# A change to a kernel

A Trainium2 kernel in raw Bass. Each change is traced through the code before it is run; then its result is given, and at the end why.

## The inputs

From the reference program:

~~~python
kernel_name = 'mk_flamingo_gated_d4_seqx_r8_8a6472'
~~~

The reference program's inputs, by name, type and shape:

~~~text
x: float32 [4, 512, 128]
ctx_1024: float32 [4, 77, 128]
mask_BxSxS2_bk0: bool [4, 512, 77]
mask_Bx1x1xS2_bf1: bool [4, 1, 1, 77]
g_xattn: float32 [4]
g_ffn: float32 [4]
L0_xattn_Wq: float32 [128, 128]
L0_xattn_bq: float32 [128]
L0_xattn_Wk: float32 [128, 128]
L0_xattn_bk: float32 [128]
L0_xattn_Wv: float32 [128, 128]
L0_xattn_bv: float32 [128]
L0_xattn_Wo: float32 [128, 128]
L0_xattn_bo: float32 [128]
L0_ffn_router_w: float32 [128, 8]
L0_ffn_router_b: float32 [8]
L0_ffn_expert_w: float32 [8, 128, 128]
L0_ffn_expert_b: float32 [8, 128]
L1_xattn_Wq: float32 [128, 128]
L1_xattn_Wk: float32 [128, 128]
L1_xattn_Wv: float32 [128, 128]
L1_xattn_gq: float32 [128]
L1_xattn_bq: float32 [128]
L1_xattn_gk: float32 [128]
L1_xattn_bk: float32 [128]
L1_xattn_gv: float32 [128]
L1_xattn_bv: float32 [128]
L1_ffn_gate_w: float32 [8, 128]
L1_ffn_wg: float32 [8, 512, 128]
L1_ffn_bg: float32 [8, 512]
L1_ffn_wi: float32 [8, 512, 128]
L1_ffn_bi: float32 [8, 512]
L1_ffn_wo: float32 [8, 128, 512]
L1_ffn_bo: float32 [8, 128]
L2_xattn_Wq: float32 [128, 1024]
L2_xattn_bq: float32 [1024]
L2_xattn_Wk: float32 [128, 1024]
L2_xattn_bk: float32 [1024]
L2_xattn_Wv: float32 [128, 1024]
L2_xattn_bv: float32 [1024]
L2_xattn_Wo: float32 [1024, 128]
L2_xattn_bo: float32 [128]
L2_ffn_g1: float32 [128]
L2_ffn_Wq: float32 [128, 128]
L2_ffn_Wdkv: float32 [128, 64]
L2_ffn_Wuk: float32 [64, 128]
L2_ffn_Wuv: float32 [64, 128]
L2_ffn_Wo: float32 [128, 128]
L2_ffn_g2: float32 [128]
L2_ffn_gate_w: float32 [128, 8]
L2_ffn_w1: float32 [8, 128, 256]
L2_ffn_w2: float32 [8, 256, 128]
L3_xattn_w_q: float32 [128, 128]
L3_xattn_b_q: float32 [128]
L3_xattn_w_k: float32 [128, 128]
L3_xattn_b_k: float32 [128]
L3_xattn_w_v: float32 [128, 128]
L3_xattn_b_v: float32 [128]
L3_xattn_w_o: float32 [128, 128]
L3_xattn_b_o: float32 [128]
L3_ffn_Wp1: float32 [128, 128]
L3_ffn_bp1: float32 [128]
L3_ffn_Wp2: float32 [128, 8]
L3_ffn_bp2: float32 [8]
L3_ffn_W1: float32 [8, 128, 256]
L3_ffn_b1: float32 [8, 256]
L3_ffn_W2: float32 [8, 256, 128]
L3_ffn_b2: float32 [8, 128]
L3_ffn_Wo: float32 [128, 128]
L3_ffn_bo: float32 [128]
~~~

## The kernel

This version passes the check below. Parts that the changes do not touch are left out, as marked.

~~~python
import numpy as np
import concourse.bass as bass
from concourse import mybir
from contextlib import ExitStack
F32 = mybir.dt.float32
BF16 = mybir.dt.bfloat16
F16 = mybir.dt.float16
I32 = mybir.dt.int32
U8 = mybir.dt.uint8
ALU = mybir.AluOpType
ACT = mybir.ActivationFunctionType
AX = mybir.AxisListType
B, S, D = 4, 512, 128
KEYS = 77
H, HD = 16, 8
HD2 = 64
P = 128
TB = S // P
NT = B * TB
HK = H * KEYS
RG = 4
GK = H // RG * KEYS
CK = B * KEYS
NC = -(-HK // P)
LAST = HK - (NC - 1) * P
E = 8
HID1 = 512
HID2 = 256
# ... lines 29 to 36 stand in the diff
TOP1, TOP2, TOP2N = 8, 19, 18
RANKS = 17
# ... lines 39 to 41 left out
SLOTS = NT * P * K2 // P + E - 1
EXPERT = 2 * HID1 + 2 * J1 + HID1
GATED = 2 * HID1 + 2 * J1
# ... lines 45 to 49 left out
X0, F0, X1, F1, X2, MLA, MOE, X3, F3 = range(9)
KV1 = 2
ROUNDS = {X0: 1, F0: 1, X1: 2, F1: 1, X2: 1, MLA: 2, MOE: 1, X3: 1, F3: 1}
# ... lines 53 to 55 left out
ROUND0 = {s: before(ROUNDS, s, KV1) + (KV1 if s == X1 else 0) for s in range(9)}
TURN0 = {s: before(TURNED, s, KV1) + (KV1 if s == X1 else 0) for s in range(9)}
X_NEW = {X0: NT, F0: B + NT, X1: NT, F1: 2 * B, X2: NT, MLA: B, MOE: NT * E, X3: B + NT, F3: B}
XNEW0 = {s: 2 + sum(X_NEW[i] for i in range(s)) for s in range(10)}
# ... lines 60 to 62 left out
FOLD = {X0: 0, X1: 1, X3: 2}
WARM = {F1: 10, MLA: 18, MOE: 10, F3: 10}
# ... lines 65 to 71 stand in the diff
        self.n = k if g is None else g * u + k
        self.group = k // TB if g is None else (g + k // TB if u == TB else None)
    def slot(self, m):
        return self.k % m
def skewed_loop(eng, steps, total, unroll):
    deep = max(lag for _, lag in steps)
    turns = (total - deep) // unroll
    t = 0
    while t < total + deep:
        if t == deep and turns > 1:
            with eng.Fori(0, turns) as g:
                for i in range(unroll):
                    for f, lag in steps:
                        f(Tile(g, unroll, t + i - lag))
            t += turns * unroll
        else:
            for f, lag in steps:
                if 0 <= t - lag < total:
                    f(Tile(None, unroll, t - lag))
            t += 1
class Chain:
    def __init__(self, eng, sem, base=0):
        self.eng, self.sem, self.base, self.k = eng, sem, base, 0
    def link(self, ins):
        self.k += 1
        ins.then_inc(self.sem, 1)
        self.eng.wait_ge(self.sem, self.base + self.k)
GROUPS = {
    "a": [("ident", P), ("hm", H), ("hg", H // RG), ("desc", E), ("gates", 8), ("ctxT", CK),
          ("0wq", D), ("0wk", D), ("0wv", D), ("0wo", D), ("0b", 3), ("0bo", D)],
    "b": [("0we", E * D), ("0eb", D), ("0rw", E), ("0rb", E),
# ... lines 103 to 109 stand in the diff
PLACE = {}
WIDTH = {}
_at = 0
for _g, _items in GROUPS.items():
    _start = _at
    for _n, _w in _items:
        PLACE[_n] = (_at, _w)
# ... lines 117 to 123 stand in the diff
            return ctx.enter_context(nc.sbuf_tensor(name, shape, dt))
        def sem(name):
            return ctx.enter_context(nc.semaphore(name))
        W = sb("W", [P, PACKED])
        def w(name, rows=P):
            a, n = PLACE[name]
            return W[0:rows, a:a + n]
        x = sb("x", [P, NT, D])
        FT = sb("FT", [P, B * S])
# ... lines 133 to 139 stand in the diff
        VW = sb("VW", [P, B, NC, D])
        VBD = sb("VBD", [P, HK])
        att = sb("att", [P, 4, HK])
        PT = sb("PT", [P, 2, NC, P])
        C = sb("C", [P, B * HK])
        U = sb("U", [P, E * EXPERT])
        mask_u8 = sb("mask_u8", [P, NT * KEYS], U8)
# ... lines 147 to 153 stand in the diff
        ve = sb("ve", [P, NT])
        msq = sb("msq", [P, NT])
        rstd = sb("rstd", [P, NT])
        rrms = sb("rrms", [P, NT])
        minus_half = sb("minus_half", [P, TB])
# ... lines 159 to 167 stand in the diff
        chosen = sb("chosen", [P, B], I32)
        r_s = PT[:, 0, 0:TB, :]
        att_flat = att[:, :, :].rearrange("p a n -> p (a n)")
# ... lines 171 to 173 left out
        xn_at = (xn_s, PT[:, 1, 4:8, :])
# ... lines 175 to 187 left out
        KBD_flat = KBD[:, :, :].rearrange("p b n -> p (b n)")
        VW_flat = VW[:, :, :, :].rearrange("p b c n -> p (b c n)")
        xn1 = KBD_flat[:, 0:NT * ROW].rearrange("p (t d) -> p t d", d=ROW)
        PT_flat = PT[:, :, :, :].rearrange("p a c n -> p (a c n)")
# ... lines 192 to 211 left out
        src_row, dst_row, owner = (VBD[:, 704 + k * SLOTS:704 + (k + 1) * SLOTS].bitcast(I32) for k in range(3))
        W1M = U[:, 0:E * HID2].rearrange("p (e n) -> p e n", e=E)
# ... lines 214 to 231 stand in the diff
        sel = att[:, 0:2, 0:SEL]
        hh3 = att_flat[:, 2 * HK:2 * HK + 2 * J2 * S].rearrange("p (a f n) -> p a f n", a=2, f=J2)
        bo3 = att_flat[:, 2 * HK + 2 * J2 * S + 6 * B * E:2 * HK + 2 * J2 * S + 6 * B * E + D]
        G3 = att_flat[:, 2 * HK + 2 * J2 * S:2 * HK + 2 * J2 * S + 6 * B * E].rearrange("p (k b e) -> p k b e", k=6, e=E)
        wide = PT[:, :, 0:E, :]
# ... lines 237 to 243 stand in the diff
        s_stats, s_aggr, s_ve, s_rstd, s_xn = map(sem, ("stats_done", "aggregated", "var_eps", "rstd_done", "normed"))
        turned, turned_sb = sem("turned"), sem("turned_copied")
        x_new = sem("x_new")
# ... lines 247 to 253 left out
        kbd, vbd, vw_ps, vw_sb, vw_bo = map(sem, ("kbd_done", "vbd_done", "vw_ps", "vw_sb", "vw_bo"))
        fold_ps, fold_act, fold_dve = sem("fold_ps"), sem("fold_act"), sem("fold_dve")
# ... lines 256 to 268 stand in the diff
        h3_ps, h3_sb, r3_ps, r3_sb, o3_ps = map(sem, ("h3_ps", "h3_sb", "r3_ps", "r3_sb", "o3_ps"))
# ... lines 270 to 277 left out
        sent = [sem(f"sent{r}") for r in range(SENT)]
# ... lines 279 to 285 stand in the diff
            return LAYER[s] * NT
        def wait(eng, sm, value):
            if isinstance(value, int) and value <= 0:
                return
            eng.wait_ge(sm, value)
# ... lines 291 to 294 left out
        def tok(b, i, n=1):
            return bass.ds(b * TB + i, n)
        def cols(b, n=S):
            return bass.ds(b * n, n)
# ... lines 299 to 313 left out
        def folded(u):
            h, k = divmod(u, 3)
# ... lines 316 to 325 stand in the diff
        block = ctx.enter_context(nc.Block())
        @block.sync
        def _(sp):
            for sm, n in CREDITS:
                sp.sem_inc(sm, n)
            def load(dst, src, g):
                sp.dma_start(dst, src).then_inc(ld[g], 16)
# ... lines 333 to 343 left out
            sp.wait_ge(rows_set, 2)
            sp.dma_start(normed1.rearrange("(t p) d -> p t d", p=P), xn1[:, :, :]).then_inc(xn_out, 16)
            for r in range(SENT):
                sp.wait_ge(sent[r], 16 * len(range(r, SLOTS, SENT)))
            for b in range(B):
                for a in range(K2):
                    rows = bass.ds(a * NT * P + b * S, S)
                    sp.dma_start(back[a][:, b * TB:(b + 1) * TB, :],
# ... lines 352 to 359 stand in the diff
                sp.dma_start(out[b * S:(b + 1) * S, :].rearrange("(t p) d -> p t d", p=P),
                             x[:, b * TB:(b + 1) * TB, :]).then_inc(stored, 16)
            sp.wait_ge(stored, 16 * B)
        @block.tensor
        def _(pe):
            mm = pe.matmul
            ident = w("ident")
            pe.wait_ge(ld["a"], 16)
# ... lines 368 to 371 left out
            def turn(nth, rounds, rows=P, s=None, b=0):
# ... lines 373 to 375 left out
                bank = 7 if s is None else turn_bank(s, b)
# ... lines 377 to 380 left out
            def prepare(s, after):
                starts(pe, s)
                first = B if s == MLA else 0
# ... lines 384 to 477 left out
            def cross(s):
# ... lines 479 to 503 left out
                def turn_probs(t):
                    pe.wait_ge(probs, t.n + n0 + 3)
                    if isinstance(t.n, int) and t.n == 0 and s != X2:
                        pe.wait_ge(vw_sb, (FOLD[s] + 1) * B + 1)
                    for k in range(3):
                        pe.wait_ge(probsT, t.n * 3 + 3 * n0 + k + 1)
                        for c in range(4 * k, min(4 * k + 4, NC)):
                            m = P if c < NC - 1 else LAST
                            q = pe.transpose(ps[0:m, (3 if s == X2 else 4) + k, (c % 4) * P:(c % 4 + 1) * P],
                                             att[:, 2 + t.slot(2), c * P:c * P + m], ident)
                        q.then_inc(probsT_ps, 1)
                    if isinstance(t.n, int) and t.n == 0 and s in (X0, X3):
                        pe.wait_ge(vw_bo, {X0: 1, X3: 3}[s])
# ... lines 517 to 519 left out
                def product(t):
                    pe.wait_ge(x_new, t.n + XNEW0[s] + (B if s == X3 else 0) - (1 if s == X2 else 0))
# ... lines 522 to 531 left out
                    pe.wait_ge(vw_bo, 2)
# ... lines 533 to 539 stand in the diff
            def experts():
# ... lines 541 to 543 left out
                pe.wait_ge(x_new, x0)
                def chunk(c):
# ... lines 546 to 550 left out
                    def down(u):
                        e, j = divmod(u, J2)
                        pe.wait_ge(silu, c * units + UNIT0 + u + 1)
                        if j == 0:
                            pe.wait_ge(x_new, c * per + (e - 1) * TB + x0)
# ... lines 556 to 653 left out
            cross(X2)
# ... lines 655 to 722 stand in the diff
            keys_values(X3)
            def rotate(b):
# ... lines 725 to 727 left out
                mm(ps[:, 3 + b % 3, :], w("rot"), FT[:, b * S:(b + 1) * S], start=True, stop=True).then_inc(rot_ps, 1)
            def q3(b):
                turned_copied(X3, b)
                pe.wait_ge(q_sb, b + B)
                mm(ps[:, 6, :], w("3wq"), xnT_s[:, :], start=True, stop=True).then_inc(q_ps, 1)
# ... lines 733 to 766 left out
        def _(act):
# ... lines 768 to 770 left out
            def turned_copy(s, b, k, copies):
                act.wait_ge(turned, TURN0[s] + k * B + b + 2)
                for dst, scale, bias in copies:
                    if bias is not None:
                        t = go(dst, ps[:, turn_bank(s, b), :], ACT.Identity, scale=scale, bias=bias)
                    elif scale is not None:
                        t = go(dst, ps[:, turn_bank(s, b), :], ACT.Copy, scale=scale)
                    else:
                        t = go(dst, ps[:, turn_bank(s, b), :], ACT.Copy)
                t.then_inc(turned_sb, 1)
# ... lines 781 to 834 left out
                def exponent(t):
                    act.wait_ge(shifted, t.n + n0 + 2)
                    act.wait_ge(probsT_ps, t.n * 3 + 3 * n0 + 3)
                    go(att[:, 2 + t.slot(2), :], att[:, t.slot(2), :], ACT.Exp, scale=scale).then_inc(expd, 1)
# ... lines 839 to 883 left out
                def weigh(j):
                    act.wait_ge(out_ps, j + 1)
                    act.wait_ge(weight_set, j + 1)
                    if j >= SENT:
                        act.wait_ge(sent[j % SENT], 16 * (j // SENT))
                    go(result[:, j % SENT, :], ps[:, 6 + j % 2, 0:D], ACT.Copy, scale=weight[:, j % RING:j % RING + 1])\
                        .then_inc(out_sb, 1)
# ... lines 891 to 934 left out
            cross(X2, HD2 ** -0.5)
# ... lines 936 to 977 stand in the diff
            gate_exp(2, TOP1 + TOP2 + 12, G[:, 10, :, 0:1], G[:, 11, :, 0:1])
            hidden()
            keys_values(X3)
            for b in range(B):
                turned_copy(X3, b, 0, [(xnT_s[:, :], None, None)])
                act.wait_ge(q_ps, b + 2 * B + 1)
                go(FT[:, cols(b)], ps[:, 6, :], ACT.Identity, bias=w("3b")[:, 0:1]).then_inc(q_sb, 1)
# ... lines 985 to 991 left out
            go(hp_s[:, :], ps[:, 6, 0:B], ACT.Gelu, bias=w("bp1")).then_inc(pol_sb, 1)
# ... lines 993 to 999 left out
            def result3(t):
                act.wait_ge(r3_ps, t.n + 1)
                wait(act, o3_ps, t.n)
                go(r_s[:, :, :].rearrange("p i d -> p (i d)"), ps[:, 2, :], ACT.Identity,
                   bias=sel[:, t.slot(2), SEL - 1:SEL]).then_inc(r3_sb, 1)
            skewed_loop(act, [(gelu3, 0), (result3, 1)], B, 2)
        @block.gpsimd
        def _(pool):
# ... lines 1008 to 1052 left out
            def pick(j):
# ... lines 1054 to 1056 left out
                pool.indirect_dma_start(picked[:, j % RING, :], None, normed1,
                                        bass.IndirectOffsetOnAxis(src_row[:, j:j + 1], 0)).then_inc(got[j % RING], 16)
# ... lines 1059 to 1069 left out
            cross(X2)
            starts(pool, MLA)
# ... lines 1072 to 1086 stand in the diff
            for b in range(B):
                t = pool.tensor_scalar(heads(nb3[:, b, :]),
# ... lines 1089 to 1095 left out
        def _(dve):
            v = nc.vector
            tt, ts, stt = v.tensor_tensor, v.tensor_scalar, v.scalar_tensor_tensor
            def moments(n, src, b, rms=None, rows=P):
                counted = n - (B if n >= ROUND0[MLA] + B else 0)
                for i in range(TB):
                    v.bn_stats(stats[0:rows, b * TB + i, :], src(i)).then_inc(s_stats, 1)
# ... lines 1103 to 1106 left out
                at = slice(b * TB, (b + 1) * TB)
# ... lines 1108 to 1127 left out
            def rows_of(t, b):
                return lambda i: t[:, b * TB + i, :]
# ... lines 1130 to 1174 left out
                def largest(t):
                    if s in (X1, X2):
                        src = heads(att[:, t.slot(2), :])
                        dve.wait_ge(scores_read, t.n + (LAYER[s] - 1) * NT + 2)
                    else:
                        src = group_scores(s)
                        dve.wait_ge(scores, t.n + n0 + 3)
                        dve.wait_ge(expd, t.n + n0 + 1)
                    top = mx[:, t.slot(2), :]
                    if s not in (X1, X2):
                        top = top.rearrange("p (g h) -> p g h", g=RG)
                    v.tensor_reduce(top, src, AX.X, ALU.max).then_inc(rowmax, 1)
# ... lines 1187 to 1198 left out
                def invert(t):
                    dve.wait_ge(rowsum, t.n + n0 + 1)
                    dve.wait_ge(probs, t.n + n0 + 1)
                    v.reciprocal(ri[:, t.slot(2), :], rs[:, t.slot(2), :]).then_inc(recip, 1)
# ... lines 1203 to 1409 left out
            v.tensor_copy(identb[:, :], w("ident")).then_inc(bf_done, 1)
# ... lines 1411 to 1460 left out
            dve.wait_ge(ld["c"], 16)
# ... lines 1462 to 1466 left out
            starts(dve, X2)
# ... lines 1468 to 1474 stand in the diff
            dve.wait_ge(fold_dve, 3 * H // 2)
# ... lines 1476 to 1485 left out
            for b in range(B):
# ... lines 1487 to 1537 stand in the diff
            gate(MOE, 2, TOP1 + TOP2, None)
            experts()
            starts(dve, X3)
            dve.wait_ge(ld["e"], 16)
            dve.wait_ge(ld["m3"], 16)
            dve.wait_ge(ld["rope"], 16)
# ... lines 1544 to 1552 left out
            for b in range(B):
                xb, yb = x[:, tok(b, 0, TB), :], y[:, tok(b, 0, TB), :]
# ... lines 1555 to 1611 left out
def _pad(a):
    out = np.zeros((P, a.shape[1]), a.dtype)
    out[:a.shape[0]] = a
    return out
def _pack(i):
    f = np.float32
    ident = np.eye(P, dtype=f)
# ... lines 1619 to 1623 left out
    diag = np.where(np.arange(P)[None, :] > np.arange(P)[:, None], f(-1e30), f(0)).astype(f)
    two = lambda a: a.reshape(8, P, D).transpose(1, 0, 2).reshape(P, 8 * D)
    v = {
# ... lines 1627 to 1629 left out
        "desc": np.tile(np.arange(E, 0, -1, dtype=f), (P, 1)),
# ... lines 1631 to 1641 left out
        "lane": np.tile(np.arange(P, dtype=f), (P, 1)),
        "step": np.tile(np.arange(NT, dtype=f) * P, (P, 1)),
        "tile": np.tile(np.arange(SLOTS, dtype=f), (P, 1)),
        "order": np.tile(np.arange(K2 * NT, dtype=f) * P, (P, 1)),
        "row": np.arange(P, dtype=f)[:, None],
        "spare": -(K2 * NT * P + np.arange(SLOTS, dtype=f)[None, :] * P + np.arange(P, dtype=f)[:, None]),
        "again": np.tile((np.arange(E * NT) % NT > 0).astype(f), (P, 1)),
        "one": np.ones((P, 1), f),
# ... lines 1650 to 1656 stand in the diff
        "3b": np.stack([i["L3_xattn_b_q"], i["L3_xattn_b_k"], i["L3_xattn_b_v"]], 1),
# ... lines 1658 to 1661 left out
    order = [n for items in GROUPS.values() for n, _ in items]
# ... lines 1663 to 1668 stand in the diff
    theta = (np.arange(S, dtype=f)[:, None] / inv).astype(f)
    theta = np.tile(np.repeat(theta, 2, axis=1), (1, H)).T
    return np.ascontiguousarray(np.concatenate([np.cos(theta), np.sin(theta)], 1).astype(f))
def kernel(**inputs):
# ... lines 1673 to 1683 left out
    arrays = {
# ... lines 1685 to 1689 left out
        "moe": np.concatenate([i["L2_ffn_w1"].transpose(1, 0, 2).reshape(D, -1), down(i["L2_ffn_w2"])], 1),
# ... lines 1691 to 1696 stand in the diff
    }
    arrays = {f"in_{k}": np.ascontiguousarray(a) for k, a in arrays.items()}
    nc = _bacc.Bacc("TRN2", target_bir_lowering=False, num_devices=1)
    args = {k: nc.dram_tensor(k, a.shape, mybir.dt.from_np(a.dtype), kind="ExternalInput").ap()
            for k, a in arrays.items()}
# ... lines 1702 to 1708 stand in the diff
~~~

## The check

Each version is built for the chip and then run in the instruction-level simulator with its race detector on. The run must end, and the outputs must be finite and agree with the reference within bounds. A version can fail by a data race, a semaphore race, a deadlock, NaN or inf, wrong values, a read of memory that it has not written, or a refusal by the build. The simulator fills memory that was never written with NaN and refuses most reads of bytes that still belong to an earlier tile.

## Change 1, to the kernel above

~~~diff
--- before.py
+++ after.py
@@ -29,8 +29,6 @@
 J1, J2 = HID1 // P, HID2 // P
 LAT = 64
 VE = HD + 1
-PIECES = 3
-PSCALE = 1024.0
 BANK = 512
 NEG = -3.0e38
 SEL = HID2 + J2 + J2 * D + 1
@@ -65,7 +63,29 @@
 WARM_FOLD = 4
 EARLY = 3
 UNIT0 = 2
-BLOCKS = [(i, j) for i in range(TB) for j in range(i + 1)]
+UNITS, QUADS = 2 * B, 4 * B
+LEAD = 10
+WAYS = 4
+RINGS = 3
+PROB = 3 * S + P
+VROW = H * 2 * VE
+VCOLS = TB * VROW + 2 * (16 - VE)
+def four(k):
+    n, s = divmod(k, TB)
+    first = 2 * (s // 2)
+    return n, [(g, i) for i in (2 * (s % 2), 2 * (s % 2) + 1) for g in (first, first + 1)]
+def extra(k):
+    for name, every, offset, count in (("keys", 8, -16, UNITS), ("queries", 8, -14, UNITS), ("rows", 8, -13, UNITS),
+                                       ("values", 16, -11, B), ("turn", 8, -2, UNITS), ("out", 8, 15, UNITS),
+                                       ("mix", 16, 29, B), ("write", 16, 33, B)):
+        n, rest = divmod(k - offset, every)
+        if rest == 0 and 0 <= n < count:
+            return name, n
+    return None
+STEPS = range(-16, 16 * B + 18)
+EXTRAS = [extra(k) for k in STEPS if extra(k) is not None]
+NTH = {e: n for n, e in enumerate(EXTRAS)}
+READS = {e: sum(a != "write" for a, _ in EXTRAS[:n + 1]) for n, e in enumerate(EXTRAS)}
 class Tile:
     def __init__(self, g, u, k):
         self.k = k
@@ -103,7 +123,7 @@
           ("1wq", D), ("1wkv", 2 * D), ("1gb", 6), ("1gw", E), ("1bo", D), ("below", P), ("lane", P), ("step", NT), ("tile", SLOTS),
           ("order", K2 * NT), ("row", 1), ("spare", SLOTS), ("again", E * NT), ("one", 1)],
     "c": [("2wqT", 8 * D), ("2wk", 8 * D), ("2wv", 8 * D), ("2wo", 8 * D), ("2b", 24), ("2bo", D), ("2cm", KEYS)],
-    "d": [("mwq", D), ("mwd", LAT), ("mwuk", D), ("mwuv", D), ("mwo", D), ("mg", 2), ("mgw", E), ("mcm", P)],
+    "d": [("mwd", LAT), ("mwuv", D), ("mwo", D), ("mg", 2), ("mgw", E), ("mcm", P)],
     "e": [("3wq", D), ("3wk", D), ("3wv", D), ("3wo", D), ("3b", 3), ("3bo", D), ("rot", P),
           ("wp1", D), ("bp1", 1), ("wp2", E), ("bp2", E), ("3fwo", D), ("3fbo", D)],
 }
@@ -117,7 +137,7 @@
         _at += _w
     WIDTH[_g] = (_start, _at)
 PACKED = _at
-def build(nc, x_in, packed, w_ffn1, w_moe, w_ffn3, rope, mask1, mask3, normed1, sums1, out):
+def build(nc, x_in, packed, w_ffn1, w_moe, w_mla, w_ffn3, rope, mask1, mask3, normed1, sums1, out):
     ctx = ExitStack()
     with ctx:
         def sb(name, shape, dt=F32):
@@ -133,7 +153,6 @@
         xn_s = sb("xn_s", [P, TB, D])
         xnT_s = sb("xnT_s", [P, S])
         q1_s = sb("q1_s", [P, S])
-        oT_s = (q1_s, xnT_s)
         qs = sb("qs", [P, 2, P])
         KBD = sb("KBD", [P, B, HK])
         KBG = KBD[:, :, :].rearrange("p b n -> p (b n)")[:, 0:B * GK].rearrange("p (b n) -> p b n", b=B)
@@ -147,7 +166,6 @@
         mask3_u8 = sb("mask3_u8", [P, CK], U8)
         identb = sb("identb", [P, P], BF16)
         cmaskb = sb("cmaskb", [P, HK], BF16)
-        diagb = sb("diagb", [P, P], BF16)
         tg = sb("tg", [P, 8])
         stats = sb("stats", [P, NT, 6])
         mv = sb("mv", [P, NT, 2])
@@ -159,9 +177,7 @@
         mx = sb("mx", [P, 2, H])
         rs = sb("rs", [P, 2, H])
         ri = sb("ri", [P, 2, H])
-        negm = sb("negm", [P, 2, TB])
-        rec = sb("rec", [P, TB])
-        o_sum = sb("o_sum", [P, TB, VE])
+        rec = sb("rec", [P, TB, RG, 2])
         w_all = sb("w_all", [P, NT, E])
         w_c = sb("w_c", [P, TB, E])
         hp_s = sb("hp_s", [P, B])
@@ -214,18 +230,24 @@
         W2M = U[:, E * HID2:2 * E * HID2].rearrange("p (e j d) -> p e j d", e=E, d=D)
         W3F = U[:, 4096:4096 + E * SEL].rearrange("p (e n) -> p e n", e=E)
         mneg = C[:, 0:NT * KEYS].rearrange("p (t k) -> p t k", k=KEYS)
-        KT = C[:, 0:B * S]
-        VP = KBD[:, :, :].rearrange("p b n -> p (b n)")[:, 0:NT * H * PIECES * VE // 2].bitcast(BF16)\
-            .rearrange("p (t h c d) -> p t h c d", h=H, c=PIECES, d=VE)
-        v_rest = PT[:, 0, 0:4, :].rearrange("p c n -> p (c n)")
-        PH = PT[:, :, :, :].rearrange("p a c n -> p (a c n)").bitcast(F16)\
-            .rearrange("p (a l c n) -> p a l c n", a=2, l=2, n=P)
         rope_a, rope_b = PT[:, 0, 4:8, :].rearrange("p c n -> p (c n)"), PT[:, 1, 0:4, :].rearrange("p c n -> p (c n)")
         nb3 = C[:, 0:B * HK // 2].bitcast(BF16).rearrange("p (b n) -> p b n", b=B)
-        qh = VBD[:, 0:2 * S].rearrange("p (a n) -> p a n", a=2)
-        Pm = att[:, :, :].rearrange("p a n -> p (a n)")[:, 0:2 * TB * S].rearrange("p (a i n) -> p a i n", a=2, i=TB)
+        c_s = C[:, 0:B * S]
         o_s = C[:, B * S:2 * B * S].rearrange("p (t d) -> p t d", d=D)
-        c_s = C[:, B * S:2 * B * S]
+        oT_s = C[:, 2 * B * S:2 * B * S + S]
+        unused = (C[:, 2 * B * S + S:2 * B * S + S + S // 2].bitcast(BF16), U[:, 8192 + S:8192 + S + S // 2].bitcast(BF16))
+        keys = U[:, 4096:4096 + 4 * 2 * S].rearrange("p (u m n) -> p u m n", u=4, m=2)
+        oT = U[:, 8192:8192 + S]
+        w_q = U[:, 11264:11264 + 2 * P].rearrange("p (c n) -> p c n", c=2)
+        w_uk = U[0:LAT, 11264 + 2 * P:11264 + 4 * P].rearrange("p (c n) -> p c n", c=2)
+        key_rows = U[:, 11264 + 4 * P:11264 + 4 * P + 4]
+        qT = VBD[:, 0:2 * S].rearrange("p (u n) -> p u n", u=2)
+        qmT = (q1_s, xnT_s)
+        q_rows = xn_at
+        visible = cmaskb[:, 0:2 * S].bitcast(F32)
+        homes = [att_flat[:, 0:PROB], att_flat[:, PROB:2 * PROB]] + [VW_flat[:, k * PROB:(k + 1) * PROB] for k in range(3)] \
+            + [KBD_flat[:, 0:PROB], KBD_flat[:, PROB:2 * PROB], PT_flat[:, 0:PROB]]
+        held_at = (KBD_flat[:, 2 * PROB:2 * PROB + VCOLS], att_flat[:, 2 * PROB:2 * PROB + VCOLS])
         R0 = 12 * NT * E
         sg = att_flat[:, R0:R0 + 2 * S].rearrange("p (a n) -> p a n", a=2)
         hh = att_flat[:, R0 + 2 * S:R0 + 4 * S].rearrange("p (a n) -> p a n", a=2)
@@ -237,7 +259,7 @@
         hsum = PT[:, :, E, :]
         ps = ctx.enter_context(nc.psum_tensor("ps", [P, 8, BANK], F32))
         flat = ps[:, :, :].rearrange("p b n -> p (b n)")
-        ld = {g: sem(f"loaded_{g}") for g in list(GROUPS) + ["x", "f1", "moe", "f3", "rope", "m1", "m3"]}
+        ld = {g: sem(f"loaded_{g}") for g in list(GROUPS) + ["x", "f1", "moe", "mla", "f3", "rope", "m1", "m3"]}
         consts = sem("consts")
         tanh_done = sem("tanh_done")
         bf_done = sem("bf_done")
@@ -256,13 +278,10 @@
         staged, scores, scores_read, rowmax, shifted = map(sem, ("q_staged", "scores", "scores_read", "rowmax", "shifted"))
         expd, rowsum, recip, probs, probsT_ps, probsT, attn_out = map(
             sem, ("exp_done", "rowsum", "recip", "probs", "probsT_ps", "probsT", "attn_out"))
-        m_scores, m_rowmax, m_expd, m_probsT_ps, m_probsT, m_attn, m_rec, m_normed = map(
-            sem, ("m_scores", "m_rowmax", "m_expd", "m_probsT_ps", "m_probsT", "m_attn", "m_rec", "m_normed"))
-        ones_set, ot_ps, ot_sb, yo_ps = map(sem, ("ones_set", "ot_ps", "ot_sb", "yo_ps"))
-        head_q = sem("head_q")
-        m_high, m_summed = sem("m_high"), sem("m_summed")
-        v_chain, v_split = sem("v_chain"), sem("v_split")
-        mla_ps, v_ps, mla_sb = sem("mla_ps"), sem("v_ps"), sem("mla_sb")
+        mla_ps, mla_sb, zeros_set, ones_set, mask_set = map(sem, ("mla_ps", "mla_sb", "zeros_set", "ones_set", "mask_set"))
+        extra_ps, extra_read = sem("extra_ps"), sem("extra_read")
+        qk_ps, qk_max, kq_ps, kq_exp = map(sem, ("qk_ps", "qk_max", "kq_ps", "kq_exp"))
+        diag_set, pv_ps, oT_sb, m_rec = map(sem, ("diag_set", "pv_ps", "oT_sb", "m_rec"))
         e0_staged, e0_ps, e0_read, e0_summed = map(sem, ("e0_staged", "e0_ps", "e0_read", "e0_summed"))
         up_ps, silu, gated, down_ps = map(sem, ("up_ps", "silu", "gated", "down_ps"))
         pol, pol_sb, sel_done, sel_chain = sem("pol"), sem("pol_sb"), sem("sel_done"), sem("sel_chain")
@@ -279,7 +298,6 @@
         sum_made = sem("sum_made")
         summed = [sem(f"summed{b}") for b in range(B)]
         CREDITS = [(turned, 1), (turned_sb, 1), (vw_ps, 2), (vw_sb, 1), (e0_ps, 2), (e0_read, 2), (e0_summed, 2), (up_ps, 2), (silu, 2), (down_ps, 4),
-                   (m_expd, 4), (m_probsT, 3), (m_normed, 1), (m_summed, 1), (m_scores, 8), (m_probsT_ps, 6), (m_attn, 2),
                    (x_new, 2), (scores, 2), (scores_read, 1), (shifted, 1), (expd, 2), (probs, 2), (probsT_ps, 6),
                    (probsT, 3), (attn_out, 2)]
         def tiles_before(s):
@@ -316,10 +334,12 @@
             return (KBD[:, :, :], C[:, :].rearrange("p (b n) -> p b n", b=B), VWT)[k][:, :, h * KEYS:(h + 1) * KEYS]
         def attended(s, t):
             return ps[:, 6 + t.slot(2), 0:D] if s == X2 else ps[:, 7, t.slot(2) * D:(t.slot(2) + 1) * D]
-        def batch_and_head(t):
-            return t.n // H, t.n % H
-        def values_of(b, j, h):
-            return VP[:, tok(b, j), bass.ds(h, 1), :, :].rearrange("p t h c d -> p (t h c d)")
+        def put(name, n):
+            return NTH[name, n] + 1
+        def read(name, n):
+            return READS[name, n]
+        def probabilities(n, g):
+            return homes[4 * (n % 2) + g]
         def starts(eng, s):
             if s > X0:
                 eng.wait_ge(x_new, XNEW0[s])
@@ -352,8 +372,9 @@
                                  sums1[rows, :].rearrange("(t p) d -> p t d", p=P)).then_inc(summed[b], 16)
             sp.wait_ge(x_new, XNEW0[X2])
             load(U[:, 0:2 * E * HID2], w_moe, "moe")
+            load(U[:, 11264:11264 + 4 * P + 4], w_mla, "mla")
+            sp.wait_ge(x_new, XNEW0[MOE])
             load(U[:, 11264:11264 + 2 * S], rope, "rope")
-            sp.wait_ge(x_new, XNEW0[MLA])
             load(U[:, 4096:4096 + E * SEL], w_ffn3, "f3")
             for b in range(B):
                 sp.wait_ge(x_new, XNEW0[F3] + b + 1)
@@ -533,7 +554,7 @@
                 else:
                     pe.wait_ge(vw_sb, FOLD[s] * B + 3)
                 if s == X2:
-                    pe.wait_ge(bf_done, 3)
+                    pe.wait_ge(bf_done, 2)
                 if s == X3:
                     pe.wait_ge(nb_set, 1)
                 skewed_loop(pe, [(score, 0), (late_fold, 0), (product, 3), (turn_probs, 2)], NT, TB if s == X2 else NT)
@@ -655,68 +676,91 @@
             pe.wait_ge(ld["d"], 16)
             def latents(b):
                 turned_copied(MLA, b)
-                mm(ps[:, 6, :], w("mwq"), xnT_s[:, :], start=True, stop=True).then_inc(mla_ps, 1)
-                mm(ps[0:LAT, 5, :], w("mwd"), xnT_s[:, :], start=True, stop=True).then_inc(mla_ps, 1)
+                wait(pe, mla_sb, b)
+                mm(ps[0:LAT, 6, :], w("mwd"), FT[:, cols(b)], start=True, stop=True).then_inc(mla_ps, 1)
             prepare(MLA, latents)
-            for b in range(B):
-                pe.wait_ge(mla_sb, b * 2 + 2)
-                for i in range(TB):
-                    t = mm(ps[:, b, i * D:(i + 1) * D], c_s[0:LAT, b * S + i * P:b * S + (i + 1) * P], w("mwuv", LAT),
-                           start=True, stop=True)
-                t.then_inc(v_ps, 1)
-                pe.wait_ge(mla_sb, 2 * B)
-                if b >= 2:
-                    pe.wait_ge(mla_sb, 2 * B + b - 1)
-                mm(ps[:, 4 + 2 * (b % 2), :], w("mwuk", LAT), c_s[0:LAT, b * S:(b + 1) * S], start=True, stop=True)\
-                    .then_inc(mla_ps, 1)
-            pe.wait_ge(mla_sb, 3 * B)
-            pe.wait_ge(v_split, B)
-            pe.wait_ge(ones_set, 2)
-            pe.wait_ge(bf_done, 3)
-            def score(t):
-                n = t.n
-                b, _ = batch_and_head(t)
-                pe.wait_ge(head_q, n + 1)
-                for i in range(TB):
-                    pe.wait_ge(m_expd, n * 4 + i + 1)
-                    z = (i + 1) * P
-                    mm(ps[:, i, i * P:z], identb[:, :], diagb[:, :], start=True, stop=False, skip_group_check=True)
-                    mm(ps[:, i, 0:z], qh[:, t.slot(2), i * P:(i + 1) * P], KT[:, bass.ds(b * S, z)], start=False, stop=True,
-                       skip_group_check=True).then_inc(m_scores, 1)
-            def turn_probs(t):
-                n = t.n
-                for k in range(3):
-                    pe.wait_ge(m_probsT, n * 3 + k + 1)
-                    for c in range(4 * k, min(4 * k + 4, len(BLOCKS))):
-                        i, j = BLOCKS[c]
-                        if j == 0:
-                            pe.wait_ge(m_expd, n * 4 + i + 5)
-                        q = pe.transpose(ps[:, 4 + k, (c % 4) * P:(c % 4 + 1) * P],
-                                         Pm[:, t.slot(2), i, j * P:(j + 1) * P], ident)
-                    q.then_inc(m_probsT_ps, 1)
-            def weigh(t):
-                n = t.n
-                b, h = batch_and_head(t)
-                pe.wait_ge(m_summed, n + 1)
-                for c, (i, j) in enumerate(BLOCKS):
-                    if c % 4 == 0:
-                        pe.wait_ge(m_probsT, n * 3 + c // 4 + 4)
-                    for half in range(2):
-                        q = mm(ps[:, 7, i * PIECES * VE:(i + 1) * PIECES * VE], PH[:, t.slot(2), half, c, :],
-                               values_of(b, j, h), start=(j == 0 and half == 0), stop=(j == i and half == 1))
-                q.then_inc(m_attn, 1)
-            skewed_loop(pe, [(score, 0), (turn_probs, 1), (weigh, 2)], B * H, 2)
-            pe.wait_ge(m_normed, B * H + 1)
-            for b in range(B):
-                for i in range(TB):
-                    t = pe.transpose(ps[:, b, i * P:(i + 1) * P], o_s[:, b * TB + i, :], ident)
-                t.then_inc(ot_ps, 1)
-            for b in range(B):
-                pe.wait_ge(ot_sb, b + 1)
-                for i in range(TB):
-                    t = mm(ps[:, 4 + b, i * D:(i + 1) * D], oT_s[b % 2][:, i * P:(i + 1) * P], w("mwo"),
-                           start=True, stop=True)
-                t.then_inc(yo_ps, 1)
+            pe.wait_ge(ld["mla"], 16)
+            pe.wait_ge(mla_sb, B)
+            def beside(name, n):
+                if (name, n) != EXTRAS[0]:
+                    last = EXTRAS[NTH[name, n] - 1]
+                    pe.wait_ge(extra_read, read(*last))
+                    if last[0] == "write":
+                        pe.wait_ge(x_new, XNEW0[MLA] + last[1] + 1)
+                bank = ps[:, 7, :]
+                b, c = divmod(n, 2)
+                block_of = lambda i: slice(i * P, (i + 1) * P)
+                if name == "keys":
+                    t = mm(bank, w_uk[:, c, :], c_s[0:LAT, cols(b)], start=True, stop=True)
+                elif name == "queries":
+                    t = mm(bank, w_q[:, c, :], FT[:, cols(b)], start=True, stop=True)
+                elif name == "rows":
+                    for i in range(TB):
+                        t = mm(bank[:, block_of(i)], FT[:, b * S + i * P:b * S + (i + 1) * P], w_q[:, c, :],
+                               start=True, stop=True)
+                elif name == "values":
+                    for i in range(TB):
+                        t = mm(bank[:, block_of(i)], c_s[0:LAT, n * S + i * P:n * S + (i + 1) * P], w("mwuv", LAT),
+                               start=True, stop=True)
+                elif name == "turn":
+                    pe.wait_ge(qk_max, 2 * TB * WAYS * (n + 1))
+                    for i in range(TB):
+                        t = pe.transpose(bank[:, block_of(i)], q_rows[n % 2][:, i, :], ident)
+                elif name == "out":
+                    pe.wait_ge(oT_sb, n + 1)
+                    for i in range(TB):
+                        t = pe.transpose(bank[:, block_of(i)], oT[:, block_of(i)], ident)
+                elif name == "mix":
+                    for i in range(TB):
+                        t = pe.transpose(bank[:, block_of(i)], o_s[:, n * TB + i, :], ident)
+                else:
+                    for i in range(TB):
+                        t = mm(bank[:, block_of(i)], oT_s[:, block_of(i)], w("mwo"), start=True, stop=True)
+                t.then_inc(extra_ps, 1)
+            def score(n, g, i, t):
+                u, m = divmod(n, 2)
+                rows = slice(32 * g, 32 * g + 32)
+                if t % (2 * TB * WAYS) == 0:
+                    pe.wait_ge(extra_read, read("queries", u))
+                wait(pe, qk_max, t - RINGS + 1)
+                mm(ps[:, 2 * (t % RINGS), 0:(i + 1) * P], qT[rows, u % 2, i * P:(i + 1) * P],
+                   keys[rows, u % 4, m, 0:(i + 1) * P], start=True, stop=True).then_inc(qk_ps, 1)
+            def score_by_key(n, g, j, t):
+                u, m = divmod(n, 2)
+                rows = slice(32 * g, 32 * g + 32)
+                if t % (2 * TB * WAYS) == 0:
+                    pe.wait_ge(extra_read, read("turn", u))
+                wait(pe, kq_exp, t - RINGS + 1)
+                mm(ps[:, 2 * (t % RINGS) + 1, 0:S - j * P], keys[rows, u % 4, m, j * P:(j + 1) * P],
+                   qmT[u % 2][rows, j * P:S], start=True, stop=True).then_inc(kq_ps, 1)
+            def weigh(n, j):
+                u, m = divmod(n, 2)
+                b, c = divmod(u, 2)
+                if j == 0:
+                    if n % 4 == 0:
+                        pe.wait_ge(extra_read, read("values", b))
+                    if m == 0:
+                        wait(pe, oT_sb, u)
+                    pe.wait_ge(diag_set, WAYS * (n + 1))
+                for g in range(WAYS):
+                    at = j * VROW + (4 * c + g) * 4 * VE + m * 2 * VE
+                    t = mm(ps[32 * g:32 * g + 32, 6, j * P:S], held_at[b % 2][:, at:at + 32],
+                           probabilities(n, g)[:, j * S:j * S + S - j * P],
+                           start=(m == 0 and j == 0), stop=(m == 1 and j == TB - 1))
+                if j == TB - 1:
+                    t.then_inc(pv_ps, 1)
+            for k in STEPS:
+                if extra(k) is not None:
+                    beside(*extra(k))
+                if 0 <= k - 5 < TB * QUADS:
+                    weigh(*divmod(k - 5, TB))
+                for way in range(WAYS):
+                    if 0 <= k + LEAD < TB * QUADS:
+                        n, which = four(k + LEAD)
+                        score(n, *which[way], WAYS * (k + LEAD) + way)
+                    if 0 <= k < TB * QUADS:
+                        n, which = four(k)
+                        score_by_key(n, *which[way], WAYS * k + way)
             prepare(MOE, lambda b: route(MOE, b, w("mgw")))
             pe.wait_ge(ld["moe"], 16)
             experts()
@@ -936,42 +980,56 @@
             starts(act, MLA)
             act.wait_ge(ld["d"], 16)
             for b in range(B):
-                turned_copy(MLA, b, 0, [(xnT_s[:, :], w("mg")[:, 0:1], None)])
-                act.wait_ge(mla_ps, b * 2 + 1)
-                go(FT[:, cols(b)], ps[:, 6, :], ACT.Copy, scale=HD ** -0.5).then_inc(mla_sb, 1)
-                act.wait_ge(mla_ps, b * 2 + 2)
-                go(c_s[0:LAT, cols(b)], ps[0:LAT, 5, :], ACT.Copy).then_inc(mla_sb, 1)
-            for b in range(B):
-                act.wait_ge(mla_ps, 2 * B + b + 1)
-                go(KT[:, cols(b)], ps[:, 4 + 2 * (b % 2), :], ACT.Copy).then_inc(mla_sb, 1)
-            act.wait_ge(mla_sb, 3 * B)
-            def exponents(t, tiles):
-                n = t.n
-                if 0 in tiles:
-                    act.wait_ge(m_probsT_ps, n * 3 + 3)
-                for i in tiles:
-                    act.wait_ge(m_rowmax, n * 4 + i + 1)
-                    z = (i + 1) * P
-                    go(Pm[:, t.slot(2), i, 0:z], ps[:, i, 0:z], ACT.Exp, bias=negm[:, t.slot(2), i:i + 1])\
-                        .then_inc(m_expd, 1)
-            def first_exponents(t):
-                exponents(t, range(TB - 1))
-            def last_exponent(t):
-                exponents(t, [TB - 1])
-            def high_half(t):
-                n = t.n
-                act.wait_ge(m_attn, n + 1)
-                for k in range(3):
-                    act.wait_ge(m_probsT_ps, n * 3 + k + 7)
-                    m = min(4, len(BLOCKS) - 4 * k)
-                    go(PH[:, t.slot(2), 0, 4 * k:4 * k + m, :].rearrange("p c n -> p (c n)"), ps[:, 4 + k, 0:m * P],
-                       ACT.Copy, scale=PSCALE).then_inc(m_high, 1)
-            skewed_loop(act, [(first_exponents, 0), (high_half, 1), (last_exponent, 0)], B * H, 2)
-            for b in range(B):
-                act.wait_ge(ot_ps, b + 1)
-                if b >= 2:
-                    act.wait_ge(yo_ps, b - 1)
-                go(oT_s[b % 2][:, :], ps[:, b, :], ACT.Copy).then_inc(ot_sb, 1)
+                turned_copy(MLA, b, 0, [(FT[:, cols(b)], w("mg")[:, 0:1], None)])
+                act.wait_ge(mla_ps, b + 1)
+                go(c_s[0:LAT, cols(b)], ps[0:LAT, 6, :], ACT.Copy).then_inc(mla_sb, 1)
+            act.wait_ge(ld["mla"], 16)
+            act.wait_ge(ones_set, 4)
+            def beside(name, n):
+                if name in ("out", "write"):
+                    return
+                act.wait_ge(extra_ps, put(name, n))
+                bank = ps[:, 7, :]
+                by_tile = bank.rearrange("p (i d) -> p i d", d=D)
+                if name == "keys":
+                    for m in range(2):
+                        t = go(keys[:, n % 4, m, :], bank, ACT.Identity, scale=key_rows[:, m:m + 1],
+                               bias=key_rows[:, 2 + m:3 + m])
+                elif name == "queries":
+                    t = go(qT[:, n % 2, :], bank, ACT.Copy, scale=HD ** -0.5)
+                elif name == "rows":
+                    t = go(q_rows[n % 2][:, :, :], by_tile, ACT.Copy, scale=HD ** -0.5)
+                elif name == "values":
+                    for i in range(TB):
+                        half = held_at[n % 2][:, i * VROW:(i + 1) * VROW].rearrange("p (r k) -> p r k", k=4 * VE)
+                        for m in range(2):
+                            a = m * 3 * VE
+                            t = go(half[:, :, a:a + HD], bank[:, i * P:(i + 1) * P]
+                                   .rearrange("p (r m d) -> p r m d", m=2, d=HD)[:, :, m, :], ACT.Copy)
+                elif name == "turn":
+                    t = go(qmT[n % 2][:, :], bank, ACT.Copy)
+                else:
+                    t = go(oT_s, bank, ACT.Copy)
+                t.then_inc(extra_read, 1)
+            def exponent(n, g, j, t):
+                if t % (TB * WAYS) == 0:
+                    wait(act, pv_ps, n - 1)
+                act.wait_ge(kq_ps, t + 1)
+                go(probabilities(n, g)[:, j * S:j * S + S - j * P], ps[:, 2 * (t % RINGS) + 1, 0:S - j * P], ACT.Exp)\
+                    .then_inc(kq_exp, 1)
+            for k in STEPS:
+                if k >= 13 and (k - 13) % 8 == 0 and (k - 13) // 8 < UNITS:
+                    u = (k - 13) // 8
+                    act.wait_ge(pv_ps, 2 * u + 2)
+                    if u >= 1:
+                        act.wait_ge(extra_ps, put("out", u - 1))
+                    go(oT, ps[:, 6, :], ACT.Copy).then_inc(oT_sb, 1)
+                if extra(k) is not None:
+                    beside(*extra(k))
+                if 0 <= k < TB * QUADS:
+                    n, which = four(k)
+                    for way in range(WAYS):
+                        exponent(n, *which[way], WAYS * k + way)
             starts(act, MOE)
             for b in range(B):
                 turned_copy(MOE, b, 0, [(FT[:, cols(b)], w("mg")[:, 1:2], None)])
@@ -1072,15 +1130,23 @@
             roots(MLA)
             for b in range(B):
                 root(ROUND0[MLA] + B + b, b, msq, rrms)
-            pool.memset(VP[:, :, :, 0, HD:VE], 1.0).then_inc(ones_set, 1)
-            pool.memset(VP[:, :, :, 1:PIECES, HD:VE], 0.0).then_inc(ones_set, 1)
-            pool.wait_ge(mla_sb, 3 * B)
-            def head_queries(t):
-                b, h = batch_and_head(t)
-                pool.wait_ge(m_scores, t.n * 4 + 4)
-                tt(qh[:, t.slot(2), :], FT[:, cols(b)], w("hm")[:, bass.ds(h, 1)].to_broadcast([P, S]), ALU.mult)\
-                    .then_inc(head_q, 1)
-            skewed_loop(pool, [(head_queries, 0)], B * H, 2)
+            for held in held_at:
+                pool.memset(held, 0.0).then_inc(zeros_set, 1)
+            pool.wait_ge(zeros_set, 2)
+            for held in held_at:
+                for m in range(2):
+                    ones = held[:, 0:TB * VROW].rearrange("p (r k) -> p r k", k=4 * VE)
+                    a = m * 3 * VE + HD
+                    pool.memset(ones[:, :, a:a + 1], 1.0).then_inc(ones_set, 1)
+            def hide_later_keys(n, g):
+                diag = probabilities(n, g).rearrange("p (c n) -> p c n", n=P)[:, 0:PROB // P:TB, :]
+                pool.affine_select(diag, diag, [[0, TB], [1, P]], ALU.is_ge, 0.0, base=0, channel_multiplier=-1)\
+                    .then_inc(diag_set, 1)
+            for n in range(QUADS):
+                for half in range(2):
+                    pool.wait_ge(kq_exp, TB * WAYS * n + 2 * WAYS * (half + 1))
+                    for g in (2 * half, 2 * half + 1):
+                        hide_later_keys(n, g)
             starts(pool, MOE)
             roots(MOE)
             pool.wait_ge(ld["m3"], 16)
@@ -1468,7 +1534,6 @@
             moments_of_x(X2)
             dve.wait_ge(ld["d"], 16)
             v.tensor_copy(heads(cmaskb[:, :]), w("2cm").unsqueeze(1).to_broadcast([P, H, KEYS])).then_inc(bf_done, 1)
-            v.tensor_copy(diagb[:, :], w("mcm")).then_inc(bf_done, 1)
             for b in range(B):
                 normed(ROUND0[X2] + b, TURN0[X2] + b, rows_of(x, b), xn_of(TURN0[X2] + b), b)
             add_output_bias(X2)
@@ -1487,51 +1552,44 @@
                 normed(n0 + b, None, rows_of(x, b), rows_of(y, b), b)
             dve.wait_ge(s_xn, TB * (n0 + B))
             norm_y(MLA, n0 + B, rrms)
-            c = Chain(dve, v_chain)
-            for b in range(B):
-                dve.wait_ge(v_ps, b + 1)
-                heads_of = lambda a: a.rearrange("p (t h d) -> p t h d", h=H, d=HD)
-                piece = lambda k: VP[:, b * TB:(b + 1) * TB, :, k, 0:HD]
-                c.link(v.tensor_copy(piece(0), heads_of(ps[:, b, :])))
-                c.link(tt(heads_of(v_rest), heads_of(ps[:, b, :]), piece(0), ALU.subtract))
-                c.link(v.tensor_copy(piece(1), heads_of(v_rest)))
-                tt(piece(2), heads_of(v_rest), piece(1), ALU.subtract).then_inc(v_split, 1)
-                dve.wait_ge(v_split, b + 1)
-            def maxima(t, tiles):
-                for i in tiles:
-                    dve.wait_ge(m_scores, t.n * 4 + i + 9)
-                    v.tensor_reduce(negm[:, t.slot(2), i:i + 1], ps[:, i, 0:(i + 1) * P], AX.X, ALU.max, negate=True)\
-                        .then_inc(m_rowmax, 1)
-            def low_half(t):
-                n = t.n
-                for k in range(3):
-                    dve.wait_ge(m_high, n * 3 + k + 1)
-                    m = min(4, len(BLOCKS) - 4 * k)
-                    high, low = (PH[:, t.slot(2), half, 4 * k:4 * k + m, :].rearrange("p c n -> p (c n)")
-                                 for half in range(2))
-                    stt(low, ps[:, 4 + k, 0:m * P], PSCALE, high, ALU.mult, ALU.subtract).then_inc(m_probsT, 1)
-            def sum_pieces(t):
-                dve.wait_ge(m_attn, t.n + 3)
-                dve.wait_ge(m_normed, t.n + 1)
-                o = ps[:, 7, 0:TB * PIECES * VE].rearrange("p (i c d) -> p i d c", c=PIECES, d=VE)
-                v.tensor_reduce(o_sum[:, :, :], o, AX.X, ALU.add).then_inc(m_summed, 1)
-            def invert(t):
-                dve.wait_ge(m_summed, t.n + 2)
-                v.reciprocal(rec[:, :].unsqueeze(2), o_sum[:, :, HD:VE]).then_inc(m_rec, 1)
-            def divide(t):
-                b, h = batch_and_head(t)
-                dve.wait_ge(m_rec, t.n + 1)
-                tt(o_s[:, tok(b, 0, TB), bass.ds(h * HD, HD)], o_sum[:, :, 0:HD],
-                   rec[:, :].unsqueeze(2).to_broadcast([P, TB, HD]), ALU.mult).then_inc(m_normed, 1)
-            skewed_loop(dve, [(sum_pieces, 3), (lambda t: maxima(t, [0]), 0), (invert, 3), (lambda t: maxima(t, [1]), 0),
-                              (divide, 3), (lambda t: maxima(t, [2, 3]), 0), (low_half, 1)], B * H, 2)
-            for b in range(B):
-                dve.wait_ge(yo_ps, b + 1)
-                yb = y[:, tok(b, 0, TB), :]
-                tt(yb, yb, ps[:, 4 + b, :].rearrange("p (i d) -> p i d", d=D), ALU.add).then_inc(x_new, 1)
-                if b >= 1:
-                    dve.wait_ge(x_new, XNEW0[MLA] + b)
-                    moments(ROUND0[MOE] + b - 1, rows_of(y, b - 1), b - 1, rms=b + 2)
+            v.memset(visible[:, 0:S - P], 0.0).then_inc(mask_set, 1)
+            v.tensor_copy(visible[:, S - P:S], w("mcm")).then_inc(mask_set, 1)
+            dve.wait_ge(mask_set, 2)
+            def largest(n, g, i, t):
+                u, m = divmod(n, 2)
+                if t % (2 * TB * WAYS) == 0:
+                    dve.wait_ge(extra_read, read("rows", u))
+                dve.wait_ge(qk_ps, t + 1)
+                wait(dve, qk_max, t - 1)
+                z, at = (i + 1) * P, 32 * g + VE * m + HD
+                v.tensor_tensor_reduce(unused[t % 2][:, 0:z], ps[:, 2 * (t % RINGS), 0:z], visible[:, S - z:S], -1.0, -NEG,
+                                       ALU.add, ALU.min, q_rows[u % 2][:, i, at:at + 1]).then_inc(qk_max, 1)
+            def beside(name, n):
+                if name == "out":
+                    b, c = divmod(n, 2)
+                    dve.wait_ge(extra_ps, put(name, n))
+                    o = ps[:, 7, :].rearrange("p (i g r) -> p i g r", i=TB, g=WAYS)[:, :, :, 0:2 * VE]\
+                        .rearrange("p i g (m d) -> p i g m d", m=2)
+                    v.reciprocal(rec[:, :, :, :].unsqueeze(4), o[:, :, :, :, HD:VE]).then_inc(m_rec, 1)
+                    dve.wait_ge(m_rec, n + 1)
+                    half = o_s[:, b * TB:(b + 1) * TB, c * (D // 2):(c + 1) * (D // 2)]
+                    tt(half.rearrange("p i (g m d) -> p i g m d", g=WAYS, m=2), o[:, :, :, :, 0:HD],
+                       rec[:, :, :, :].unsqueeze(4).to_broadcast([P, TB, WAYS, 2, HD]), ALU.mult).then_inc(extra_read, 1)
+                elif name == "write":
+                    dve.wait_ge(extra_ps, put(name, n))
+                    yb = y[:, tok(n, 0, TB), :]
+                    tt(yb, yb, ps[:, 7, :].rearrange("p (i d) -> p i d", d=D), ALU.add)\
+                        .then_inc(x_new, 1)
+                    if n < B - 1:
+                        dve.wait_ge(x_new, XNEW0[MLA] + n + 1)
+                        moments(ROUND0[MOE] + n, rows_of(y, n), n, rms=n + 3)
+            for k in STEPS:
+                if 0 <= k + LEAD < TB * QUADS:
+                    n, which = four(k + LEAD)
+                    for way in range(WAYS):
+                        largest(n, *which[way], WAYS * (k + LEAD) + way)
+                if extra(k) is not None:
+                    beside(*extra(k))
             starts(dve, MOE)
             moments(ROUND0[MOE] + B - 1, rows_of(y, B - 1), B - 1, rms=B + 2)
             norm_y(MOE, ROUND0[MOE], rstd)
@@ -1650,7 +1708,7 @@
         "2wqT": two(i["L2_xattn_Wq"].T), "2wk": i["L2_xattn_Wk"], "2wv": i["L2_xattn_Wv"], "2wo": two(i["L2_xattn_Wo"]),
         "2b": np.concatenate([_columns(i["L2_xattn_" + k]) for k in ("bq", "bk", "bv")], 1),
         "2bo": _rows(i["L2_xattn_bo"], KEYS), "2cm": causal,
-        "mwq": i["L2_ffn_Wq"], "mwd": i["L2_ffn_Wdkv"], "mwuk": _pad(i["L2_ffn_Wuk"]), "mwuv": _pad(i["L2_ffn_Wuv"]),
+        "mwd": i["L2_ffn_Wdkv"], "mwuv": _pad(i["L2_ffn_Wuv"]),
         "mwo": i["L2_ffn_Wo"], "mg": np.stack([i["L2_ffn_g1"], i["L2_ffn_g2"]], 1), "mgw": i["L2_ffn_gate_w"],
         "mcm": diag,
         "3wq": i["L3_xattn_w_q"], "3wk": i["L3_xattn_w_k"], "3wv": i["L3_xattn_w_v"], "3wo": i["L3_xattn_w_o"],
@@ -1663,6 +1721,20 @@
     for n in order:
         assert v[n].shape == (P, PLACE[n][1]), (n, v[n].shape)
     return np.ascontiguousarray(np.concatenate([v[n] for n in order], 1))
+def _places():
+    return np.array([[32 * (h % 8 // 2) + VE * (h % 2) + d for d in range(HD)] for h in range(8)]).reshape(-1)
+def _mla(i):
+    f = np.float32
+    out = np.zeros((P, 4 * P + 4), f)
+    for c in range(2):
+        out[:, c * P + _places()] = i["L2_ffn_Wq"][:, c * D // 2:(c + 1) * D // 2]
+        out[:LAT, (2 + c) * P + _places()] = i["L2_ffn_Wuk"][:, c * D // 2:(c + 1) * D // 2]
+    for m in range(2):
+        for g in range(WAYS):
+            a = 32 * g + VE * m
+            out[a:a + HD, 4 * P + m] = 1.0
+            out[a + HD, 4 * P + 2 + m] = 1.0
+    return out
 def _rope():
     f = np.float32
     inv = (f(10000.0) ** (np.arange(0, HD, 2, dtype=f) / f(HD))).astype(f)
@@ -1691,6 +1763,7 @@
         "ffn3": np.concatenate([i["L3_ffn_W1"].transpose(1, 0, 2), cols_of(i["L3_ffn_b1"]),
                                 down(i["L3_ffn_W2"]).reshape(P, E, J2 * D), i["L3_ffn_b2"].T[:, :, None]],
                                2).reshape(P, -1),
+        "mla": _mla(i),
         "rope": _rope(),
         "mask1": np.ascontiguousarray(i["mask_BxSxS2_bk0"]).reshape(-1).view(np.uint32),
         "mask3": np.ascontiguousarray(np.broadcast_to(i["mask_Bx1x1xS2_bf1"].reshape(1, CK), (P, CK))).view(np.uint8),
@@ -1702,7 +1775,7 @@
     out = nc.dram_tensor("out_x", (B * S, D), F32, kind="ExternalOutput").ap()
     normed1 = nc.dram_tensor("normed1", (NT * P, ROW), F32, kind="Internal").ap()
     sums1 = nc.dram_tensor("sums1", ((K2 * NT + SLOTS) * P, D), F32, kind="Internal").ap()
-    build(nc, args["in_x"], args["in_packed"], args["in_ffn1"], args["in_moe"], args["in_ffn3"], args["in_rope"],
+    build(nc, args["in_x"], args["in_packed"], args["in_ffn1"], args["in_moe"], args["in_mla"], args["in_ffn3"], args["in_rope"],
           args["in_mask1"], args["in_mask3"], normed1, sums1, out)
     r = _run(nc, [arrays], core_ids=[0])
     return r.results[0]["out_x"].reshape(B, S, D)
~~~

### Trace

1. The diff in order.
- Constants: `PIECES`, `PSCALE` and `BLOCKS` go. A static schedule arrives: `STEPS`, `EXTRAS`, `NTH`, `READS`, `four`.
- Packing: "d" loses `mwq` and `mwuk`. A new input `w_mla` goes to U[11264:11780].
- Buffers: `diagb`, `negm` and `o_sum` go and `rec` is reshaped. MLA views are laid over C, U, VBD, att, VW, KBD, PT and cmaskb.
- Semaphores: the `m_*` set is replaced and its credits are removed.
- Sync: `mla` is loaded, and `rope` and `f3` wait for `XNEW0[MOE]`.
- PE, ACT, Pool and DVE: MLA attention is rewritten, with banks 0/2/4 for query rows, 1/3/5 for key rows, 6 for the weighted sum and 7 for extras.

2. Do the views fit and stay apart? PROB = 1664, VROW = 288, VCOLS = 1166. att and KBD hold 4928 each: two homes end at 3328 and the held values at 4494. VW holds 5120: three homes end at 4992. PT: home 7 ends at 1664, while `xn_at[1]` starts at 1792. C: c_s 0–2048, o_s to 4096, oT_s to 4608, scratch to 4864 of 4928. U: keys 4096–8192, oT to 8704, scratch to 8960, weights 11264–11780. `visible` takes 1024 of cmaskb's 1232 bf16. None overlap, and packed storage shrinks.

3. Can a load overwrite live bytes? `f3` covers U[4096:8216], over keys and oT. It now follows `sp.wait_ge(x_new, XNEW0[MOE])`, after the fourth "write". `rope` covers the MLA weights and follows the same wait. The `mla` load sits where rope was formerly loaded, after X2 starts, and PE and ACT both wait for `ld["mla"]`. These orders hold.

4. `bf_done` loses one increment. identb gives 1 and cmaskb gives 2; the printed waits become `pe.wait_ge(bf_done, 2)`. Count and wait agree.

5. Extras, residues mod 8: keys 0, queries 2, rows 3, values 5 (mod 16), turn 6, out 7, mix 13 mod 16, write 1 mod 16. No two share a step. Last: write 3 at k=81, and STEPS ends at 81.

6. ACT and DVE both increment `extra_read`. Can a wait be met by the wrong one? Each PE extra but the first starts with `pe.wait_ge(extra_read, read(*last))`, so at most one extra is unread. "write" gives no increment and READS excludes it; its follower waits on x_new instead. The increments form a chain, and bank 7 has one user at a time.

7. Ring banks. At t=3, score reuses bank 0 after `wait(pe, qk_max, 1)`, so maximum 0 is done. At t=100 the wait is 98, covering item 97, the same slot. Key scores do likewise with kq_exp. K=32 row tiles adjacent in time go to different banks, as the Trainium skill's PSUM page requires of different row tiles. Scratch `unused[t % 2]` is guarded by `wait(dve, qk_max, t - 1)`, so t-2 is finished.

8. Values and accumulation. Each pair has 36 columns: V0 at 0–7, one at 8, zeros, V1 at 27–34, one at 35. m=0 takes columns 0–31: V0 and one land on rows 0–8, zeros on 9–17. m=1 starts at 18: zeros on 0–8, V1 and one on 9–17. Rows 18–31 receive neighbouring finite columns and are ignored; the last slice ends at 18+32 = 50, which is 36 plus the 14 padded zeros. The zero memset is waited for before the ones, and ACT waits for `ones_set` 4.
 The start matmul (m=0, j=0) covers all 512 columns of its quadrant, so later j and m add. The stop flag names only the last 128 columns; by the PSUM page it has no hardware effect, and what a group check makes of it is not printed.

9. Probabilities. `four(0)` gives g 0,1 with i 0,1; s=1 finishes i 2,3 for g 0,1. Pool's first half waits 16n+8, exactly those exponents. Blocks at 0, 4, 8, 12 of 13 are the diagonal ones; `is_ge` on q-key keeps query ≥ key. Reuse of a home by n waits `pv_ps` n-1, so n-2 has been weighed; PE finishes that at step 4n before it issues the key scores of step 4n. No cycle there.

10. Maximum. visible ends in the diagonal mask, so (score+mask)·-1 reduced by min is -max, put in column 32g+9m+8. `_mla` sets the key bias to 1 on that same row, and its w_q column is zero, so key scores yield score-max. The other head's rows are zeroed by key_rows. tensor_tensor_reduce has one PSUM input and one SBUF input, which is allowed; its argument order cannot be confirmed from the printed code.

11. Write-after-read. rows n (8n-13) follows turn n-2 (8n-18). queries n follows the scores of n-2. values b at 16b-11 follows the last weigh of b-2 at 16b-12. PE order plus ACT's extra_ps wait close these, since matmuls complete in order. oT: ACT waits for out u-1, and weigh waits for `oT_sb` u. oT_s: mix 1 (45) follows write 0 (33).

12. Could the four streams block? Unit 0: turn at k=-2 needs qk_max 32; PE issued those scores by k=-3 and DVE needs only rows 0. out 0 at 15 needs oT_sb 1: ACT does it at 13 with pv_ps 2, issued by PE at 12. Middle, k=31: DVE does step 41's maxima, PE issues those scores after putting out 2, then DVE reads it; PE's step 32 waits for that read, which nothing later holds up. Last: weigh ends at 68, ACT copies at 69, out 7 at 71, mix at 77, write at 81. Every wait points to an earlier or same-step issue.

13. The division. In `tt(...)` the PSUM input has i, g, m, d as four free dims, while the Trainium skill's DVE page speaks of three 3-D patterns for tensor_tensor. i (128) and g (32, count 4) merge, leaving 16×32, 2×9, 8×1; the output and rec merge further. It is legal if the builder merges strides, which is unseen. Reciprocal and tt are separated by `dve.wait_ge(m_rec, n + 1)`.

14. The tail. x_new still rises B times, the rms index n+3 equals the old b+2, and FT is rewritten only after MOE starts. turn_bank and the moments' inner waits are left out.

15. Forecast: no race, stall or wrong index follows from the printed lines. The riskiest new access is PE's reuse of bank 7 read by two engines, closed by `pe.wait_ge(extra_read, read(*last))`. What remains is a refusal over the four-dim operand, the stop range or the new calls. A pass is expected.

Verdict before the run: it passes the check (chance of passing: 72 in 100).

### Result

The version passed the check. It also gave the right result on a Trainium2 chip.

## Why change 1 passed

A near version failed with a data race:

~~~text
RaceCondition: Single-core race (core 0)
WRITE(C) without proper synchronization with prior op WRITE(C) which is DVE instruction #1121, but this WRITE is only synchronized with DVE instructions through #1120.
Prior Instruction I-12041 : DVE TENSOR_TENSOR_REDUCE_ADD_MIN wait:S[qk_ps]>=1 out=[dt.bfloat16@C_set+9216:[[9856, 128], [1, 128]], dt.float32@xn_s_set+8:[[512, 128], [1, 1]]] in=[dt.float32@ps_set:[[4096, 128], [1, 128]], dt.float32@cmaskb_set+384:[[616, 128], [1, 128]], 300000000000000000000000000000000000000, -1] isa_opcode=174 verify=True op_name=TENSOR_TENSOR_REDUCE_ADD_MIN rd1_en=True subdim=0 shape=CustomDveShape.TTSS imm2=0.0 row=1 perf_max=0 stateful=False 
[cut]
~~~

From that version to this one:

~~~diff
--- before.py
+++ after.py
@@ -77,5 +77,5 @@
 def extra(k):
     for name, every, offset, count in (("keys", 8, -16, UNITS), ("queries", 8, -14, UNITS), ("rows", 8, -13, UNITS),
-                                       ("values", 16, -12, B), ("turn", 8, -2, UNITS), ("out", 8, 15, UNITS),
+                                       ("values", 16, -11, B), ("turn", 8, -2, UNITS), ("out", 8, 15, UNITS),
                                        ("mix", 16, 29, B), ("write", 16, 33, B)):
         n, rest = divmod(k - offset, every)
@@ -236,5 +236,5 @@
         o_s = C[:, B * S:2 * B * S].rearrange("p (t d) -> p t d", d=D)
         oT_s = C[:, 2 * B * S:2 * B * S + S]
-        unused = C[:, 2 * B * S + S:2 * B * S + S + S // 2].bitcast(BF16)
+        unused = (C[:, 2 * B * S + S:2 * B * S + S + S // 2].bitcast(BF16), U[:, 8192 + S:8192 + S + S // 2].bitcast(BF16))
         keys = U[:, 4096:4096 + 4 * 2 * S].rearrange("p (u m n) -> p u m n", u=4, m=2)
         oT = U[:, 8192:8192 + S]
@@ -753,4 +753,6 @@
                 if extra(k) is not None:
                     beside(*extra(k))
+                if 0 <= k - 5 < TB * QUADS:
+                    weigh(*divmod(k - 5, TB))
                 for way in range(WAYS):
                     if 0 <= k + LEAD < TB * QUADS:
@@ -760,6 +762,4 @@
                         n, which = four(k)
                         score_by_key(n, *which[way], WAYS * k + way)
-                if 0 <= k - 5 < TB * QUADS:
-                    weigh(*divmod(k - 5, TB))
             prepare(MOE, lambda b: route(MOE, b, w("mgw")))
             pe.wait_ge(ld["moe"], 16)
@@ -1561,6 +1561,7 @@
                     dve.wait_ge(extra_read, read("rows", u))
                 dve.wait_ge(qk_ps, t + 1)
+                wait(dve, qk_max, t - 1)
                 z, at = (i + 1) * P, 32 * g + VE * m + HD
-                v.tensor_tensor_reduce(unused[:, 0:z], ps[:, 2 * (t % RINGS), 0:z], visible[:, S - z:S], -1.0, -NEG,
+                v.tensor_tensor_reduce(unused[t % 2][:, 0:z], ps[:, 2 * (t % RINGS), 0:z], visible[:, S - z:S], -1.0, -NEG,
                                        ALU.add, ALU.min, q_rows[u % 2][:, i, at:at + 1]).then_inc(qk_max, 1)
             def beside(name, n):
~~~

The tightest place is the scratch output of `v.tensor_tensor_reduce`, which nothing reads but which every maximum on DVE writes.

In the near version all maxima wrote the same `unused`. The message's prior write fits item t=0: it waits `qk_ps` >= 1, writes C from bf16 element 9216 (column 4608) and puts its result at `xn_s` column 8. The other write is cut; it is likely t=1. That item would wait only for `qk_ps` 2, and PE issues score 1 without any `qk_max` wait, so nothing ties t=1 to t=0. PE's ring wait reaches only item t-3.

This version alternates `unused[t % 2]` between C and U and adds `wait(dve, qk_max, t - 1)`. Item t=1 writes U. Item t=2 returns to C after `qk_max` 1, when item 0 is complete. At t=100 the wait is 99, so items 0 to 98 are complete, the last user of that buffer included.

The deciding rule comes from the message: DVE issue order does not order two DVE writes. The Trainium skill's VectorE page says the DRAIN between ops is no data-visibility fence, though its measurements are of read-after-write. Whether the near version would give wrong output on a chip is not shown.

The trace in hindsight. Step 7 met the reported fault: "so t-2 is finished" closes the pair of t and t-2, and the two buffers remove the pair of t and t-1; the near version left both open. The other differing lines serve steps 9 and 11: with `weigh` after the key scores, PE's `kq_exp` wait at step 4n would need an exponent that waits for a weigh not yet issued, and "values" at -12 would be put before the last weigh of b-2. Two wordings are false. Step 4, "the printed waits become": only the one in `cross` becomes 2; the MLA one is deleted. Step 6, "waits on x_new instead": after a write the follower waits on both `extra_read` and `x_new`. The recounted schedule, ring and layout numbers hold.

The pass settles the doubts that rested on unseen behaviour: the stop range in step 8, the argument order in step 10 and the four-dim operand in step 13. It also covers `turn_bank` and the inner waits of `moments`, left out at step 14. Step 15 named bank 7 the riskiest access, whereas the near failure was in the scratch.

To carry over. When consecutive DVE instructions share a throwaway output, check its write-after-write order as for a live buffer: find the semaphore wait that covers the last writer of the same bytes, and count it against the number of buffers.
